# A change to a kernel

A Trainium2 kernel in Tile for eight cores. Each change is traced through the code before it is run; then its result is given, and at the end why.

## The inputs

From the reference program:

~~~python
kernel_name = 'mk_adj_preln_d1_adj_256_38f256'
_drawn_inputs = setup_float32
def setup_float32(seed: int = 0):
    np.random.seed(seed)
    _w = jnp.asarray
    def _rec_inputs():
        import jax
        import jax.numpy as jnp
        _gk = jax.random.key(0)
        x = -0.0005207 + 1.001 * jax.random.normal(jax.random.fold_in(_gk, 1), (8192, 256), jnp.float32)
        _w = (1.0 + jnp.arange(8192, dtype=jnp.float32)) ** -0.5
        _w = _w / _w.mean()
        _pij = jnp.clip(0.000488281 * _w[:, None] * _w[None, :], 0.0, 1.0)
        _a = jax.random.uniform(jax.random.fold_in(_gk, 2), (8192, 8192)) < _pij
        _a = jnp.logical_or(_a, jnp.eye(8192, dtype=bool))
        _af = _a.astype(jnp.float32)
        adj = _af
        return x, adj
    x, adj = _rec_inputs()
    def _L0_gnn_setup():
        import jax, jax.numpy as jnp
        import numpy as np
        N = 8192
        F = 256
        NEG_INF = -9000000000000000.0
        ALPHA = 0.2
        THRESH = 1e-06
        key = jax.random.key(0)
        k1, k2, k3, k4 = jax.random.split(key, 4)
        x = jax.random.normal(k1, (N, F), jnp.float32)
        h0 = jax.random.normal(k2, (N, F), jnp.float32)
        limit = float(np.sqrt(6.0 / (2 * F + 1)) * 1.414)
        a = jax.random.uniform(k3, (2 * F, 1), jnp.float32, -limit, limit)
        temp = jnp.zeros((5,), jnp.float32)
        adj = jax.random.bernoulli(k4, 0.005, (N, N)).astype(jnp.float32)
        adj = jnp.maximum(adj, jnp.eye(N, dtype=jnp.float32))
        return {'x': x, 'h0': h0, 'a': a, 'temp': temp, 'adj': adj, 'l': 1}
    _L0_gnn_all = _L0_gnn_setup()
    _L0_gnn_in = {k: v for k, v in _L0_gnn_all.items() if k in ('h0', 'a', 'temp', )}
    del _L0_gnn_all
    return {
        "x": x,
        "adj": adj,
        "L0_gnn_h0": _L0_gnn_in["h0"],
        "L0_gnn_a": _L0_gnn_in["a"],
        "L0_gnn_temp": _L0_gnn_in["temp"],
    }
def setup_float32(seed=0):
    import zlib
    import numpy as np
    out = dict(_drawn_inputs(seed))
    spreads = {'L0_gnn_temp': (0.0, 0.8)}
    factors = {}
    for name, (base, spread) in spreads.items():
        noise = np.random.default_rng([zlib.crc32(name.encode()), seed]).standard_normal(out[name].shape)
        drawn = base * np.exp(spread * noise) if base else spread * noise
        out[name] = jnp.asarray(drawn.astype(out[name].dtype))
    for name, factor in factors.items():
        out[name] = (out[name] * factor).astype(out[name].dtype)
    return out
def setup_inputs():
    return {k: jnp.asarray(v).astype(jnp.bfloat16) for k, v in setup_float32(0).items()}
~~~

## The kernel

This version passes the check below.

~~~python
from contextlib import ExitStack
import numpy as np
import ml_dtypes
from concourse import mybir
BF = mybir.dt.bfloat16
F32 = mybir.dt.float32
A = mybir.AluOpType
AF = mybir.ActivationFunctionType
NA = 3
THRESH = 1e-6
EPS = 1e-5
PSL = 384
def input_shard_spec():
    c8 = ("core_a", "core_b", "hbm")
    return {"adj": (c8, None), "x": (c8, None), "L0_gnn_h0": (c8, None)}
def kernel(tc, ins, outs):
    nc = tc.nc
    ET = mybir.EngineType
    adj, x, h0 = ins["adj"], ins["x"], ins["L0_gnn_h0"]
    a_in, temp = ins["L0_gnn_a"], ins["L0_gnn_temp"]
    out = outs[0]
    groups = [list(range(8))]
    p = np.arange(128)
    ident_d = nc.inline_tensor(np.eye(128).astype(ml_dtypes.bfloat16), name="c_ident")
    jm = np.zeros((128, 132), np.float32)
    jm[:, :128] = (p[:, None] % 32 == p[None, :] % 32)
    jm[:, 128:] = (p[:, None] // 32 == np.arange(4)[None, :])
    jm_d = nc.inline_tensor(jm, name="c_jm")
    adjv = adj.rearrange("(qi pb ii par) (R q c) -> par pb q ii qi R c", qi=4, pb=4, ii=32, par=2, R=8, q=4)
    def rows(t):
        return t.rearrange("(q pb jj par) f -> q jj pb (par f)", q=4, pb=4, jj=32, par=2)
    xv, h0v = rows(x), rows(h0)
    outv = out.rearrange("(R q pb jj par) f -> par pb q jj R f", R=8, q=4, pb=4, jj=32, par=2)
    xs = ExitStack()
    with tc.sbuf_pool(name="p0", bufs=1) as p0, tc.sbuf_pool(name="pw", bufs=1) as pw, tc.sbuf_pool(name="pm", bufs=1) as pm:
        hm = p0.tile([128, 8, 258], BF, name="hm")
        featA = p0.tile([128, 8, NA, 256], BF, name="featA")
        sm = p0.tile([128, 64], F32, name="sm")
        coe, Ds, invD = sm[:, 0:5], sm[:, 8:16], sm[:, 16:24]
        c2p, hc1, k0, nc3, gam = (sm[:, i:i + 1] for i in range(24, 29))
        c1c = sm[:, 1:2]
        kap, fs = sm[:, 32:40], sm[:, 40:48]
        DT = p0.tile([128, 8, 2], F32, name="DT")
        D2 = p0.tile([128, 8, 8], BF, name="D2")
        ucol = p0.tile([128, 8, 4], F32, name="ucol")
        c32 = p0.tile([128, 4], F32, name="c32")
        ft = p0.tile([128, 256], BF, name="ft")
        zz = p0.tile([128, 8, 5], F32, name="zz")
        Wt = [pw.tile([128, 32, 128, 2], BF, name=f"W{b}", offset=b * 16384) for b in range(8)]
        hoff = 6 * 16384
        O_ST, O_MX, O_H = 0, 12288, 20480 + 2048
        O_R = O_H + 33024
        O_MXD = O_R + 4096
        def ht(shape, dt, name, off):
            return pw.tile(shape, dt, name=name, offset=hoff + off)
        h_all = pm.tile([128, 8, 8, 258], BF, name="h_all", offset=O_H)
        r_row = pm.tile([128, 8, 256], BF, name="r_row", offset=O_R)
        rr = r_row[:].rearrange("p R c -> p (R c)")
        with tc.psum_pool(name="acc", bufs=2) as accp, tc.psum_pool(name="s2p", bufs=2) as s2p:
            with tc.collective(replica_groups=groups, shared_outs=[r_row[:], h_all[:], featA[:]], sems=6) as c1:
                order = tc.manual_schedule(engines={ET.PE, ET.DVE, ET.Activation, ET.Pool, ET.SP})
                order.__enter__()
                xt = ht([128, 4, 2, 256], BF, "xt", 0)
                for q in range(4):
                    eng = nc.sync if q % 2 == 0 else nc.scalar
                    eng.dma_start(out=xt[32 * q:32 * q + 32].rearrange("p pb par f -> p pb (par f)"), in_=xv[q])
                ident = ht([128, 128], BF, "ident", 12288)
                nc.gpsimd.dma_start(ident[:], ident_d[:])
                jt = ht([128, 132], F32, "jt", 12288 + 256)
                nc.gpsimd.dma_start(jt[:], jm_d[:])
                a_sb = ht([128, 4], BF, "a_sb", 13120)
                nc.gpsimd.dma_start(a_sb[:], a_in.rearrange("(w p) o -> p (w o)", w=4, p=128))
                tb = ht([128, 5], BF, "tb", 13152)
                nc.gpsimd.dma_start(tb[:], temp[:].partition_broadcast(128))
                nc.vector.memset(c32[:, 0:1], 1.0 / 32)
                nc.vector.memset(c32[:, 1:2], EPS)
                h = ht([128, 8, 256], BF, "h", 4096)
                stats = ht([128, 8, 6], F32, "stats", 13184)
                mv = ht([128, 8, 2], F32, "mv", 13376)
                rstd = ht([128, 8], F32, "rstd", 13440)
                nmr = ht([128, 8], F32, "nmr", 13472)
                sd = ht([128, 8], F32, "sd", 14336)
                nc.scalar.activation(sd[:, 0:1], c32[:, 1:2], AF.Sqrt)
                hT = ht([128, 2, 8, 128], BF, "hT", 8192)
                with tc.psum_pool(name="hps", bufs=1) as hps:
                    tps = [hps.tile([128, 8, 128], BF, name=f"tp{fc}") for fc in range(2)]
                    def stat(hh):
                        ks = slice(4 * hh, 4 * hh + 4)
                        for k in range(4 * hh, 4 * hh + 4):
                            nc.vector.bn_stats(stats[:, k], xt[:, k % 4, k // 4])
                            if k > 4 * hh:
                                nc.vector.bn_aggr(mv[:, k - 1], stats[:, k - 1])
                        nc.vector.bn_aggr(mv[:, k], stats[:, k])
                        nc.scalar.activation(sd[:, ks], mv[:, ks, 1], AF.Sqrt, bias=c32[:, 1:2])
                    def inv(hh):
                        ks = slice(4 * hh, 4 * hh + 4)
                        nc.vector.reciprocal(rstd[:, ks], sd[:, ks])
                        nc.vector.scalar_tensor_tensor(nmr[:, ks], mv[:, ks, 0], -1.0, rstd[:, ks], A.mult, A.mult)
                    def relu_act(k):
                        nc.scalar.activation(h[:, k], xt[:, k % 4, k // 4], AF.Relu, scale=rstd[:, k:k + 1], bias=nmr[:, k:k + 1])
                    def relu_ts(eng, k):
                        eng.tensor_scalar(h[:, k], xt[:, k % 4, k // 4], mv[:, k, 0:1], rstd[:, k:k + 1], A.subtract, A.mult)
                        eng.tensor_scalar(h[:, k], h[:, k], 0.0, None, A.max)
                    def flip_h(hh, order):
                        for k in order:
                            for fc in range(2):
                                nc.tensor.transpose(tps[hh][:, 4 * fc + k], h[:, 4 * hh + k, fc * 128:(fc + 1) * 128], ident[:])
                    stat(0)
                    nc.vector.bn_stats(stats[:, 4], xt[:, 0, 1])
                    inv(0)
                    for k in range(3):
                        relu_act(k)
                    relu_ts(nc.gpsimd, 3)
                    flip_h(0, range(4))
                    for k in range(5, 8):
                        nc.vector.bn_stats(stats[:, k], xt[:, k % 4, k // 4])
                        nc.vector.bn_aggr(mv[:, k - 1], stats[:, k - 1])
                    nc.vector.bn_aggr(mv[:, 7], stats[:, 7])
                    nc.scalar.activation(sd[:, 4:8], mv[:, 4:8, 1], AF.Sqrt, bias=c32[:, 1:2])
                    nc.scalar.activation(c32[:, 2:3], c32[:, 1:2], AF.Exp)
                    inv(1)
                    for k in range(4, 8):
                        relu_ts(nc.vector, k)
                        if k == 5:
                            nc.vector.tensor_copy(hT[:, 0, 0:4], tps[0][:, 0:4])
                            nc.scalar.copy(hT[:, 1, 0:4], tps[0][:, 4:8])
                    flip_h(1, range(4))
                    nc.vector.tensor_copy(hT[:, 0, 4:8], tps[1][:, 0:4])
                    nc.scalar.copy(hT[:, 1, 4:8], tps[1][:, 4:8])
                    rps = hps.tile([128, 256], F32, name="rps")
                    fu = hps.tile([128, 48], F32, name="fu")
                    hTq = hT[:].rearrange("f c (par pb) (q jj) -> f c q pb jj par", par=2, q=4)
                    for q in range(4):
                        for fc in range(2):
                            nc.tensor.matmul(
                                rps[32 * q:32 * q + 32, :],
                                a_sb[:, 2 + fc:3 + fc].broadcast_to([128, 32]),
                                hTq[:, fc, q],
                                start=(fc == 0), stop=(fc == 1),
                            )
                    rmine = ht([128, 256], BF, "rmine", 13504)
                    nc.scalar.activation(rmine[:], rps[:], AF.Exp, scale=0.8)
                    c1.remote_dma_broadcast_einops(r_row[:], rmine[:], remote_sem=c1.sems[0], repeat="R p c -> S p R c")
                    c1.wait_inc(c1.sems[0], 16, acquire=[r_row[:]])
                    fps = fu[:, 0:16].rearrange("p (k w) -> p k w", w=2)
                    for k in range(8):
                        for fc in range(2):
                            nc.tensor.matmul(fps[:, k], hT[:, fc, k], a_sb[:, fc::2], start=(fc == 0), stop=(fc == 1))
                    fsb = ht([128, 8, 2], F32, "fsb", 14016)
                    nc.vector.tensor_copy(fsb[:], fps)
                    D = Ds
                    nc.scalar.activation(D, fsb[:, :, 1], AF.Exp, scale=0.2)
                    f2q = ht([128, 8, 2], F32, "f2q", 14272)
                    nc.vector.tensor_tensor(f2q[:], fsb[:], fsb[:], A.mult)
                    mk = ht([128, 8, 4], F32, "mk", 14080)
                    nc.vector.tensor_tensor(
                        mk[:], fsb[:, :, 0:1].broadcast_to([128, 8, 4]),
                        jt[:, 128:132].unsqueeze(1).broadcast_to([128, 8, 4]), A.mult,
                    )
                    nc.vector.tensor_tensor(hm[:, :, 257], f2q[:, :, 0], f2q[:, :, 1], A.max)
                    nc.vector.tensor_copy(hm[:, :, 256], D)
                    ups = fu[:, 16:48]
                    nc.tensor.matmul(ups, jt[:, 0:128], mk[:].rearrange("p a b -> p (a b)"), start=True, stop=True)
                    for k in range(8):
                        if k % 3 == 1:
                            nc.scalar.activation(hm[:, k, 0:256], h[:, k], AF.Copy, scale=D[:, k:k + 1])
                            if k == 4:
                                nc.scalar.activation(ucol[:].rearrange("p a b -> p (a b)"), ups, AF.Exp, scale=-0.8)
                        else:
                            nc.vector.tensor_scalar(hm[:, k, 0:256], h[:, k], D[:, k:k + 1], None, A.mult)
                    for hh in range(4):
                        c1.remote_dma_broadcast_einops(
                            h_all[:, :, 2 * hh:2 * hh + 2], hm[:, 2 * hh:2 * hh + 2],
                            remote_sem=c1.sems[1 + hh], repeat="R p k f -> S p R k f",
                        )
                        c1.wait_inc(c1.sems[1 + hh], 16, acquire=[h_all[:, :, 2 * hh:2 * hh + 2]])
                    nc.scalar.activation(invD, fsb[:, :, 1], AF.Exp, scale=-0.2)
                    nc.scalar.activation(coe, tb[:], AF.Exp, scale=-1.0)
                    nc.vector.tensor_scalar(coe, coe, 1.0, None, A.add)
                    nc.vector.reciprocal(coe, coe)
                    c0c, c2c, c3c = sm[:, 0:1], sm[:, 2:3], sm[:, 3:4]
                    nc.vector.tensor_scalar(c2p, c2c, -1.0, 1.0, A.mult, A.add)
                    nc.vector.tensor_scalar(hc1, c1c, 0.5, None, A.mult)
                    nc.vector.tensor_scalar(nc3, c3c, -1.0, None, A.mult)
                    omc1 = sm[:, 29:30]
                    nc.vector.tensor_scalar(omc1, c1c, -1.0, 1.0, A.mult, A.add)
                    nc.vector.tensor_tensor(k0, omc1, c0c, A.mult)
                    nc.vector.tensor_tensor(gam, omc1, k0, A.subtract)
                    nc.vector.tensor_scalar(DT[:, :, 0], D, THRESH, None, A.mult)
                    nc.vector.tensor_scalar(DT[:, :, 1], D, -THRESH, None, A.mult)
                nc.scalar.activation(D2[:], h_all[:, :, :, 256], AF.Square)
                ph2p = xs.enter_context(tc.psum_pool(name="ph2", bufs=1))
                accs, s2s, cnt, sqq = {}, {}, {}, {}
                Wf = [W[:].rearrange("p k i t -> p k (i t)").bitcast(F32) for W in Wt]
                def load(b, g):
                    n = 4 * b + g
                    if b < 6:
                        k = n % 7
                    elif b == 6:
                        k = (3, 0, 1, 2)[g]
                    else:
                        k = (4, 5, 6, 4)[g]
                    if k < 4:
                        st = pw.tile([128, 2048], BF, name=f"sw{k}", offset=7 * 16384 + 4096 * k)
                    else:
                        st = pm.tile([128, 2048], BF, name=f"st{k - 4}", offset=O_ST + 4096 * (k - 4))
                    for q in range(4):
                        nc.sync.dma_start(out=st[32 * q:32 * q + 32].rearrange("p (R c) -> p R c", R=8), in_=adjv[b // 4, b % 4, q][:, g])
                    return st
                def make_mx(b, g, name, off, lo=0, hi=2048):
                    mx = pm.tile([128, hi - lo], BF, name=name, offset=off)
                    nc.vector.tensor_scalar(mx[:], rr[:, lo:hi], ucol[:, b, g:g + 1], None, A.max)
                    return mx
                def flip(b, g, st, lo=0, hi=2048):
                    nc.vector.transpose(
                        Wf[b][:, lo // 64:hi // 64, 32 * g:32 * g + 32],
                        st[:, lo:hi].bitcast(F32).rearrange("p (k j) -> p k j", j=32),
                    )
                pend, early = [], []
                def begin(b, half):
                    gd, gp = (0, 1) if half == 0 else (2, 3)
                    st_d, st_p = load(b, gd), load(b, gp)
                    i = half if b < 5 else 0
                    mxp = make_mx(b, gp, f"mxp{i}", O_MX + 4096 * i)
                    nc.gpsimd.tensor_tensor(st_p[:], st_p[:], mxp[:], A.mult)
                    return [(b, gd, st_d), (b, gp, st_p)]
                def produce(b, half, mid=None):
                    cur = early.pop() if early else begin(b, half)
                    _, gd, st_d = cur[0]
                    cut = 2048 - PSL
                    old = list(pend)
                    pend.clear()
                    if mid:
                        mid()
                    if old:
                        flip(*old[0])
                    mxd = make_mx(b, gd, "mxd", O_MXD)
                    if old:
                        flip(*old[1])
                    nc.gpsimd.tensor_tensor(st_d[:, cut:], st_d[:, cut:], mxd[:, cut:], A.mult)
                    nc.vector.tensor_tensor(st_d[:, 0:cut], st_d[:, 0:cut], mxd[:, 0:cut], A.mult)
                    pend.extend(cur)
                def produce0():
                    H = 1024
                    sts = {g: load(0, g) for g in (1, 0, 3, 2)}
                    mx = {g: pm.tile([128, 2048], BF, name=n, offset=o) for g, n, o in ((1, "mxp0", O_MX), (3, "mxp1", O_MX + 4096))}
                    mxd = pm.tile([128, 2048], BF, name="mxd", offset=O_MXD)
                    def ts(dst, g, lo):
                        nc.vector.tensor_scalar(dst, rr[:, lo:lo + H], ucol[:, 0, g:g + 1], None, A.max)
                    def tt(eng, m, g, lo):
                        eng.tensor_tensor(sts[g][:, lo:lo + H], sts[g][:, lo:lo + H], m, A.mult)
                    for g in (1, 3):
                        ts(mx[g][:, 0:H], g, 0)
                        tt(nc.gpsimd, mx[g][:, 0:H], g, 0)
                    for lo in (0, H):
                        for n, g in enumerate((0, 2)):
                            ts(mxd[:, n * H:n * H + H], g, lo)
                        for n, g in enumerate((0, 2)):
                            tt(nc.vector, mxd[:, n * H:n * H + H], g, lo)
                        if lo == 0:
                            for g in (1, 3):
                                ts(mx[g][:, H:], g, H)
                                tt(nc.gpsimd, mx[g][:, H:], g, H)
                        for g in (0, 2):
                            flip(0, g, sts[g], lo, lo + H)
                        if lo:
                            early.append(begin(1, 0))
                        for g in (1, 3):
                            flip(0, g, sts[g], lo, lo + H)
                def acc_todo(b, c):
                    if b == 0:
                        pairs = [(R, par) for hh in range(2) for par in range(2) for R in range(4 * hh, 4 * hh + 4)][2 * c:2 * c + 2]
                    else:
                        pairs = [(c, 0), (c, 1)]
                    return [(R, par, pb) for R, par in pairs for pb in range(4)]
                def acc_mm(b, R, par, pb):
                    n = cnt[b] = cnt.get(b, -1) + 1
                    nc.tensor.matmul(
                        accs[b][:], Wt[b][:, 4 * R + pb, :, par], h_all[:, R, 4 * par + pb, 0:257],
                        start=(n == 0), stop=(n == 63),
                    )
                def square(b, r0, nr, i):
                    if b in (5, 6):
                        sq = pm.tile([128, 4 * nr, 128, 2], BF, name=f"sqs{i}", offset=O_MX + 4096 + 2048 * i)
                    elif b == 7:
                        sq = pm.tile([128, 4 * nr, 128, 2], BF, name=f"sqe{i}", offset=8192 * i)
                    else:
                        sq = ht([128, 4 * nr, 128, 2], BF, f"sq{i}", 8192 * i)
                    nc.scalar.activation(sq[:], Wt[b][:, 4 * r0:4 * r0 + 4 * nr], AF.Square)
                    return sq
                def s2_mm(b, R, par, pb):
                    nr = 1 if b in (5, 6) else 4
                    r0 = R // nr * nr
                    nc.tensor.matmul(
                        s2s[b][:, 0:1], sqq[b, r0][:, 4 * (R - r0) + pb, :, par], D2[:, R, 4 * par + pb:4 * par + pb + 1],
                        start=(R + par + pb == 0), stop=(R == 7 and par == 1 and pb == 3),
                    )
                todo = {}
                def at(c, fn, *args):
                    todo.setdefault(c, []).append((fn, args))
                def do_square(b, r0, nr, i):
                    sqq[b, r0] = square(b, r0, nr, i)
                def start_block(b):
                    accs[b] = accp.tile([128, 257], F32, name="acc")
                    s2s[b] = s2p.tile([128, 4], F32, name="s2")
                LAG = 4
                for b in range(8):
                    at(8 * b, start_block, b)
                    if b in (5, 6):
                        for r in range(8):
                            at(8 * b + max(r - 3 + LAG + 1, 0), do_square, b, r, 1, r % 3)
                    else:
                        at(8 * b, do_square, b, 0, 4, 0)
                        at(8 * b + 5, do_square, b, 4, 4, 1)
                def stream(lo, hi, fill=None):
                    for c in range(lo, hi):
                        for fn, args in todo.pop(c, []):
                            fn(*args)
                        main = [(acc_mm, (c // 8,) + t) for t in acc_todo(c // 8, c % 8)] if c < 64 else [next(fill) for _ in range(8)]
                        e = c - LAG
                        side = [(s2_mm, (e // 8, e % 8, par, pb)) for par in range(2) for pb in range(4)] if 0 <= e < 64 else []
                        for k, (fn, args) in enumerate(main):
                            fn(*args)
                            if side:
                                side[k][0](*side[k][1])
                def epi_a(b):
                    acc = accs[b]
                    zr, S2n, cD, tm, zD = (zz[:, b, i:i + 1] for i in range(5))
                    nc.vector.reciprocal(zr, acc[:, 256:257])
                    nc.vector.tensor_tensor(zD, zr, Ds[:, b:b + 1], A.mult)
                    nc.scalar.activation(ft[:], acc[:, 0:256], AF.Copy, scale=zD)
                def epi_b(b):
                    zr, S2n, cD, tm, zD = (zz[:, b, i:i + 1] for i in range(5))
                    hb = hm[:, b, 0:256]
                    nc.vector.tensor_scalar(S2n, s2s[b][:, 0:1], zr, zr, A.mult, A.mult)
                    nc.vector.tensor_scalar(cD, S2n, -0.5, c2p, A.mult, A.add)
                    if b == 7:
                        nc.vector.tensor_scalar(hb, hb, cD, None, A.mult)
                    else:
                        nc.scalar.activation(hb, hb, AF.Copy, scale=cD)
                def epilogue2(b):
                    zr, S2n, cD, tm, zD = (zz[:, b, i:i + 1] for i in range(5))
                    hb = hm[:, b, 0:256]
                    nc.vector.tensor_tensor(ft[:], ft[:], hb, A.add)
                    nc.vector.tensor_scalar(hb, ft[:], DT[:, b, 0:1], DT[:, b, 1:2], A.min, A.max)
                    nc.vector.tensor_tensor(hb, ft[:], hb, A.subtract)
                    nc.scalar.activation(tm, S2n, AF.Identity, scale=hc1, bias=k0)
                    nc.scalar.activation(kap[:, b:b + 1], tm, AF.Copy, scale=invD[:, b:b + 1])
                    nc.scalar.activation(tm, tm, AF.Identity, scale=nc3, bias=c1c)
                    nc.scalar.activation(fs[:, b:b + 1], tm, AF.Copy, scale=zr)
                for b in range(9):
                    if b == 0:
                        produce0()
                        continue
                    if b < 8:
                        produce(b, 0)
                    else:
                        for it in pend:
                            flip(*it)
                    if b >= 1:
                        stream(8 * b - 8, 8 * b - 4)
                    if b >= 3:
                        epilogue2(b - 3)
                        if b - 3 == NA - 1:
                            c1.remote_dma_broadcast_einops(featA[:], hm[:, 0:NA, 0:256], remote_sem=c1.sems[5], repeat="R p k f -> S p R k f")
                            c1.wait_inc(c1.sems[5], 16, acquire=[featA[:]])
                    if b < 8:
                        produce(b, 1, (lambda: epi_a(b - 2)) if b >= 2 else None)
                    else:
                        epi_a(6)
                    if b >= 1:
                        stream(8 * b - 4, 8 * b)
                    if b >= 2:
                        epi_b(b - 2)
                ph2 = [ph2p.tile([128, 2, 256], F32, name=f"ph{i}") for i in range(4)]
                def a_mm(b, R, k):
                    nc.tensor.matmul(
                        ph2[b % 4][:, b // 4], Wt[b][:, 4 * R + k % 4, :, k // 4], featA[:, R, k],
                        start=(R == 0 and k == 0 and b < 4), stop=False, skip_group_check=True,
                    )
                fill = iter([(a_mm, (b, R, k)) for b in range(8) for R in range(8) for k in range(NA)])
                stream(64, 64 + LAG, fill)
                for fn, args in fill:
                    fn(*args)
                epilogue2(6)
                epi_a(7)
                epi_b(7)
                epilogue2(7)
                order.__exit__(None, None, None)
            NB = 8 - NA
            featB = pm.tile([128, 8, NB, 256], BF, name="featB", offset=0)
            with tc.collective(replica_groups=groups, shared_outs=[featB[:]], sems=1) as c2:
                c2.remote_dma_broadcast_einops(featB[:], hm[:, NA:8, 0:256], remote_sem=c2.sems[0], repeat="R p k f -> S p R k f")
                c2.wait_inc(c2.sems[0], 16, acquire=[featB[:]])
            og = [pm.tile([128, 8, 256], BF, name=f"og{b}", offset=O_H + 4096 * b) for b in range(7)]
            og7 = [pm.tile([128, 8, 128], BF, name=f"og7{n}", offset=O_H + 7 * 4096 + 2048 * n) for n in range(2)]
            base = pm.tile([128, 4, 2, 256], BF, name="base", offset=O_R)
            h0t = pm.tile([128, 4, 2, 256], BF, name="h0t", offset=O_MXD)
            for q in range(4):
                nc.sync.dma_start(out=base[32 * q:32 * q + 32].rearrange("p pb par f -> p pb (par f)"), in_=xv[q])
                nc.sync.dma_start(out=h0t[32 * q:32 * q + 32].rearrange("p pb par f -> p pb (par f)"), in_=h0v[q])
            for b in range(8):
                tmp = accp.tile([128, 257], F32, name="acc")
                nc.vector.scalar_tensor_tensor(tmp[:, 0:256], hm[:, b, 0:256], kap[:, b:b + 1], base[:, b % 4, b // 4], A.mult, A.add)
                nc.vector.scalar_tensor_tensor(base[:, b % 4, b // 4], h0t[:, b % 4, b // 4], gam, tmp[:, 0:256], A.mult, A.add)
            with tc.collective(replica_groups=groups, shared_outs=[o[:] for o in og + og7], sems=9) as c3:
                for b in range(8):
                    bs = base[:, b % 4, b // 4]
                    pieces = [(0, 256)] if b < 7 else [(0, 128), (128, 256)]
                    for n, (lo, hi) in enumerate(pieces):
                        for R in range(8):
                            for k in range(NB):
                                kk = NA + k
                                nc.tensor.matmul(
                                    ph2[b % 4][:, b // 4, lo:hi], Wt[b][:, 4 * R + kk % 4, :, kk // 4], featB[:, R, k, lo:hi],
                                    start=False, stop=(R == 7 and k == NB - 1), skip_group_check=True,
                                )
                        nc.vector.scalar_tensor_tensor(bs[:, lo:hi], ph2[b % 4][:, b // 4, lo:hi], fs[:, b:b + 1], bs[:, lo:hi], A.mult, A.add)
                        g = og[b][:, :, lo:hi] if b < 7 else og7[n][:]
                        c3.remote_dma_broadcast_einops(g, bs[:, lo:hi], remote_sem=c3.sems[b + n], repeat="R p f -> S p R f")
                        c3.wait_inc(c3.sems[b + n], 16, acquire=[g])
                        for q in range(4):
                            eng = (nc.sync, nc.scalar)[q % 2]
                            eng.dma_start(out=outv[b // 4, b % 4, q][:, :, lo:hi], in_=g[32 * q:32 * q + 32])
            xs.close()
~~~

## The check

Each version is built for the chip and then run in the instruction-level simulator with its race detector on. The run must end, and the outputs must be finite and agree with the reference within bounds. A version can fail by a data race, a semaphore race, a deadlock, NaN or inf, wrong values, a read of memory that it has not written, or a refusal by the build. The simulator fills memory that was never written with NaN and refuses most reads of bytes that still belong to an earlier tile. Tile gives a tile its slot at its first write; tiles of one tag take their slots in the order in which the code first writes them, while other ready work may be reordered; a deadlock over slots is found when the kernel is built.

## Change 1, to the kernel above

~~~diff
--- before.py
+++ after.py
@@ -220,14 +220,15 @@
                 def begin(b, half):
                     gd, gp = (0, 1) if half == 0 else (2, 3)
                     st_d, st_p = load(b, gd), load(b, gp)
-                    i = half if b < 5 else 0
+                    i = half if b < 6 else 0
                     mxp = make_mx(b, gp, f"mxp{i}", O_MX + 4096 * i)
-                    nc.gpsimd.tensor_tensor(st_p[:], st_p[:], mxp[:], A.mult)
+                    eng = nc.vector if (b, half) == (7, 1) else nc.gpsimd
+                    eng.tensor_tensor(st_p[:], st_p[:], mxp[:], A.mult)
                     return [(b, gd, st_d), (b, gp, st_p)]
                 def produce(b, half, mid=None):
                     cur = early.pop() if early else begin(b, half)
                     _, gd, st_d = cur[0]
-                    cut = 2048 - PSL
+                    cut = 2048 - (PSL if 1 < b < 6 else 0)
                     old = list(pend)
                     pend.clear()
                     if mid:
@@ -237,7 +238,8 @@
                     mxd = make_mx(b, gd, "mxd", O_MXD)
                     if old:
                         flip(*old[1])
-                    nc.gpsimd.tensor_tensor(st_d[:, cut:], st_d[:, cut:], mxd[:, cut:], A.mult)
+                    if cut < 2048:
+                        nc.gpsimd.tensor_tensor(st_d[:, cut:], st_d[:, cut:], mxd[:, cut:], A.mult)
                     nc.vector.tensor_tensor(st_d[:, 0:cut], st_d[:, 0:cut], mxd[:, 0:cut], A.mult)
                     pend.extend(cur)
                 def produce0():
@@ -260,7 +262,7 @@
                         if lo == 0:
                             for g in (1, 3):
                                 ts(mx[g][:, H:], g, H)
-                                tt(nc.gpsimd, mx[g][:, H:], g, H)
+                                tt(nc.gpsimd if g == 1 else nc.vector, mx[g][:, H:], g, H)
                         for g in (0, 2):
                             flip(0, g, sts[g], lo, lo + H)
                         if lo:
~~~

### Trace

1. The hunks in order.
   - `begin`: `i = half if b < 6 else 0` moves the (5,1) mask tile from `mxp0` to `mxp1` (bytes 16384..20480 of pool `pm`). The product on `st_p` moves from Pool to DVE for (7,1).
   - `produce`: `cut` becomes 2048 for b = 1, 6, 7 and stays 1664 for b = 2..5.
   - `produce`: the Pool slice product is skipped when `cut` is 2048.
   - `produce0`: the second-half product of g = 3 moves from Pool to DVE.

2. `mxp1` at b = 5: does it collide with the square tiles `sqs0..2` at `O_MX + 4096`? These cover 16384..22528 and end exactly at `O_H` = 22528. Block 5's first square is registered at c = 40 + max(0-3+5, 0) = 42. That lies in `stream(40, 44)`, in iteration b = 6. `begin(5,1)` runs in iteration 5, and the last reader of its `mxp1` is the Pool product there. `sqs0` is first written afterwards and waits for that release. For b = 6 and 7, `i` is 0, so `mxp1` is not written again while `sqs` tiles live. No overlap remains.

3. `cut` = 2048: `mxd` and `st_d` are both [128, 2048], so `st_d[:, 0:cut]` covers the whole tile on DVE. With 1664 the old split was 1664 + 384 = 2048, so no column is lost. An empty slice never reaches Pool because of `if cut < 2048`. b = 1 half 0 uses the pair made by `early.append(begin(1, 0))`; its `st_d` has no other product. The result is the same.

4. `produce0`, g = 3: `ts(mx[g][:, H:], g, H)` writes `mxp1` columns 1024..2047 on DVE, then DVE multiplies `sts[3][:, 1024:]`. Its first half is multiplied on Pool, over different columns. Both are read later by `flip(0, 3, ...)`, and Tile tracks these dependencies. The operands are bf16 in SBUF, legal for DVE. The load of g = 3 goes to `sw3`, a first use of that slot, so it waits on no flip.

5. (7,1): which slots do its loads use? For b = 7, `k = (4, 5, 6, 4)[g]`. In `begin(7, 0)`, g = 0 goes to `st0` and g = 1 to `st1`. `pend` then holds (7, 0, `st0`) and (7, 1, `st1`), unflipped. In `begin(7, 1)`, gd = 2 goes to `st2` and gp = 3 goes to k = 4, which is `st0` again, at the same bytes O_ST..O_ST+4096.

6. When is the old `st0` freed? Its last reader is `flip(7, 0, st0)`, a `nc.vector.transpose`. It is issued by `flip(*old[0])` inside `produce(7, 1)`, after `cur = early.pop() if early else begin(b, half)` and after `mid()`. So the g = 3 DMAs on SP, the first writes of the new `st0`, wait for that DVE flip.

7. What does DVE do before the flip? In the old code `begin(7,1)` put only `make_mx` on DVE; the waiting product sat on Pool. DVE then went on through `epi_a(5)` to the flip, the slot was freed, the DMA ran, and Pool continued. In the new code `eng = nc.vector if (b, half) == (7, 1)` places `tensor_tensor(st_p[:], st_p[:], mxp[:])` on DVE right after `make_mx`, ahead of the flip.

8. Can DVE bypass it? `tc.manual_schedule(engines={ET.PE, ET.DVE, ...})` is entered before this code and left after `epilogue2(7)`, so DVE takes its instructions in code order; the Trainium skill's TensorE page gives VectorE's queue as strict FIFO. The cycle is: DVE product waits for the g = 3 load; the load waits for release of the old `st0`; the release waits for the flip; the flip stands behind the product on DVE. No other engine frees the slot.

9. Do other (b, half) pairs carry the same pattern? For all of them the product on `st_p` stays on Pool. DVE's own product on `st_d` comes after both old flips, so only (7,1) closes the ring.

10. Weighing: steps 2 to 4 leave data and spaces intact. Steps 5 to 8 give a cycle that holds on every run, over a slot whose release lies behind its own consumer on DVE. The forecast is a deadlock, most likely found as a slot deadlock at build.

Verdict before the run: it deadlocks (chance of passing: 4 in 100).

### Result

The version deadlocked.

~~~text
concourse.bass_interp.DeadlockException: Deadlock detected!
Tile base_2011 (needed by I-2013, InstDMACopy from kernel.py::402) is waiting for a slot of tag 'offset=55552 bytes=4096 bufs=1 align_bytes=32' of pool 'pm' (bufs=1); all of that tag's slots are held by r_row_121.
Tile st0_1504 (needed by I-1505, InstDMACopy from kernel.py::208) is waiting for a slot of tag 'offset=0 bytes=4096 bufs=1 align_bytes=32' of pool 'pm' (bufs=1); all of that tag's slots are held by st0_1400.
If the tiles on a line above must be live at the same time, raise bufs= for their tag or give some of them another tag.
If tiles on the same bytes must be live at the same time, give one of them other bytes, for example with offset= or a larger ring window.
Core 0, ins I-1506, InstDMACopy from kernel.py::208 deadlocked waiting for instruction I-1505, InstDMACopy from kernel.py::208 to start in instruction I-1506
Core 0, ins I-1507, InstDMACopy from kernel.py::208 deadlocked waiting for instruction I-1506, InstDMACopy from kernel.py::208 to start in instruction I-1507
Core 0, ins I-1511, InstTensorTensor from kernel.py::226 deadlocked waiting for instruction I-1505, InstDMACopy from kernel.py::208 to complete in instruction I-1511
Core 0, ins I-1511, InstTensorTensor from kernel.py::226 deadlocked waiting for instruction I-1507, InstDMACopy from kernel.py::208 to complete in instruction I-1511
Core 0, ins I-1512, InstReciprocal from kernel.py::331 deadlocked waiting for instruction I-1511, InstTensorTensor from kernel.py::226 to start in instruction I-1512
Core 0, ins I-1513, InstTensorTensor from kernel.py::332 deadlocked waiting for instruction I-1512, InstReciprocal from kernel.py::331 to complete in instruction I-1513
Core 0, ins I-1514, InstActivation from kernel.py::333 deadlocked waiting for
~~~

## Trying a fix

Steps 5 to 8 found this fault. I-1511 is the moved DVE product; it waits for load I-1505 into `st0_1504`, whose slot `st0_1400` holds until the later DVE flip. `base_2011` waiting on `r_row_121` is a consequence. The product must follow `flip(*old[0])`.

~~~diff
--- before.py
+++ after.py
@@ -217,5 +217,5 @@
                         st[:, lo:hi].bitcast(F32).rearrange("p (k j) -> p k j", j=32),
                     )
-                pend, early = [], []
+                pend, early, late = [], [], []
                 def begin(b, half):
                     gd, gp = (0, 1) if half == 0 else (2, 3)
@@ -223,6 +223,8 @@
                     i = half if b < 6 else 0
                     mxp = make_mx(b, gp, f"mxp{i}", O_MX + 4096 * i)
-                    eng = nc.vector if (b, half) == (7, 1) else nc.gpsimd
-                    eng.tensor_tensor(st_p[:], st_p[:], mxp[:], A.mult)
+                    if (b, half) == (7, 1):
+                        late.append((st_p, mxp))
+                    else:
+                        nc.gpsimd.tensor_tensor(st_p[:], st_p[:], mxp[:], A.mult)
                     return [(b, gd, st_d), (b, gp, st_p)]
                 def produce(b, half, mid=None):
@@ -242,4 +244,7 @@
                         nc.gpsimd.tensor_tensor(st_d[:, cut:], st_d[:, cut:], mxd[:, cut:], A.mult)
                     nc.vector.tensor_tensor(st_d[:, 0:cut], st_d[:, 0:cut], mxd[:, 0:cut], A.mult)
+                    while late:
+                        st_l, mx_l = late.pop()
+                        nc.vector.tensor_tensor(st_l[:], st_l[:], mx_l[:], A.mult)
                     pend.extend(cur)
                 def produce0():
~~~

The (7,1) product stays on DVE but now follows both old flips, so `st0` is released before DVE waits for its reload. `mxp0` lives longer, at bytes 12288 to 16384. Its next overlapping tile is `sqe1`, first written at c = 61, after the product and the last flips in code order. No tile or byte is added, and the final flips still follow the product. A second hidden fault is the small remaining risk. Chance of passing: 93 in 100.

The patched version passed the check.

The run confirms that the ring is gone and, since the check ends, that the `base_2011` wait was a consequence of it; the patched version was not run on a chip. The patch cures the fault. The (7,1) product stays on DVE but gives up its place ahead of `mid()`, the two flips and the `st_d` product. The other hunks passed only together, so none is proven alone.

## Why change 1 failed

The rule that decides the case: a slot passes to its next tile when the last use of the old tile is done, and an engine under `tc.manual_schedule` keeps code order. Where that last use is on the same engine as work that needs the new tile, the work must therefore stand behind it. The first half comes from the slot wait in the message; the second agrees with its line in which I-1512 waits for I-1511 to start. Before the change the product sat on Pool, so DVE could reach the flip.

On a chip. The build stops while the instructions are being ordered, so no program exists and nothing reaches a chip.

The trace in hindsight. Steps 5 to 8 decided it: the shared `st0` bytes, the flip that frees them, and the product placed ahead of that flip on DVE. The printed message does not name the flip; its place behind the product follows from the code.

Recounted: `O_H` is 22528, `sqs0..2` cover 16384..22528, block 5's first square falls at c = 42, and 1664 + 384 = 2048. All hold.

The patched version keeps the moved mask tile of step 2, the `cut` of step 3 and the DVE product of step 4, and it passes the check with them.

To carry over. When work on a freshly loaded tile moves to an engine that `tc.manual_schedule` keeps in code order, find the last reader of that slot's previous tile; if that reader comes later on the same engine, the load can never start.
